# A change to a kernel

A Trainium2 kernel in raw Bass. Each change is traced through the code before it is run; then its result is given, and at the end why.

## The inputs

From the reference program:

~~~python
kernel_name = 'mk_perceiver_d1_seqx_r8_4dff60'
~~~

The reference program's inputs, by name, type and shape:

~~~text
x: float32 [64, 64, 128]
ctx_1024: float32 [64, 128, 128]
L0_xattn_Wq: float32 [128, 128]
L0_xattn_bq: float32 [128]
L0_xattn_Wk: float32 [128, 128]
L0_xattn_bk: float32 [128]
L0_xattn_Wv: float32 [128, 128]
L0_xattn_bv: float32 [128]
L0_xattn_Wo: float32 [128, 128]
L0_xattn_bo: float32 [128]
L0_xattn_gamma: float32 [128]
L0_xattn_beta: float32 [128]
L0_attn_Wq: float32 [128, 128]
L0_attn_bq: float32 [128]
L0_attn_Wk: float32 [128, 128]
L0_attn_bk: float32 [128]
L0_attn_Wv: float32 [128, 128]
L0_attn_bv: float32 [128]
L0_attn_Wo: float32 [128, 128]
L0_attn_bo: float32 [128]
L0_ffn_shared_w1: float32 [512, 128]
L0_ffn_shared_w2: float32 [128, 512]
L0_ffn_experts_w1: float32 [8, 512, 128]
L0_ffn_experts_w2: float32 [8, 128, 512]
L0_ffn_gate_w: float32 [8, 128]
~~~

## The kernel

This version passes the check below. Parts that the changes do not touch are left out, as marked.

~~~python
import numpy as np
import concourse.bass as bass
from concourse import mybir
from contextlib import ExitStack
F32 = mybir.dt.float32
F16 = mybir.dt.float16
BF16 = mybir.dt.bfloat16
U32 = mybir.dt.uint32
I32 = mybir.dt.int32
ALU = mybir.AluOpType
ACT = mybir.ActivationFunctionType
AX = mybir.AxisListType
B, S, SK, D = 64, 64, 128, 128
HEADS = 16
HD = D // HEADS
P = 128
EPS = 1e-5
E, HID = 8, 512
XSCALE = float(HD) ** -0.5
ASCALE = float(D) ** -0.5
MASKED = -1e30
CONSTS = 57
NT = B * S // P
HALVES = 16
PAIRS = 2
CB = 4
GROUPS = 4
JH = 4
UNITS = PAIRS * GROUPS
VW = 2 * HD + 1
NE = E + 1
CH = HID // P
RING = 4
GT = 4
FG = NT // GT
EARLY = 3
BEFORE = 6
BT = 2
BR = BT * P
U_N = GT * P
BU = CH // 2
T = B * S
REGION = T + BR
ROW = D + 2
BLOCKS = -(-((2 * T + E * (BR - 1)) // BR) // 8) * 8
LB = 8
N0 = BEFORE * CH
N1 = N0 + BLOCKS * BU
NU = N1 + (FG - BEFORE) * CH
NOWHERE = 1 << 20
ROWS = ["xbq", "xbk", "xbv", "xbo", "abq", "abk", "abv", "abo", "gamma", "beta"]
MATS = ["xWq", "xWk", "xWv", "xWo", "aWq", "aWk", "aWv", "aWo"]
MISC = [("xnT", 0, 1, 0), ("lg", 0, 0, 0), ("qk", 0, -2, 1),
        ("v2", 1, -2, 0), ("s", 1, -2, 1),
        ("q", 2, 1, 0), ("oT", 2, -1, 1),
        ("ctxT", 3, 1, 0), ("y", 3, -1, 1),
        ("k", 4, 1, 0), ("rank", 4, 0, 0), ("pT", 4, -2, 1),
        ("v", 5, 1, 1), ("av", 5, -2, 0),
        ("x2T", 6, -3, 1), ("z", 6, -2, 0),
        ("x1T", 7, -1, 1)]
ONCE = ("lg", "rank")
GATE_STEPS = 9
PARTS = ((0, NT - 8), (NT - 8, NT))
PART_STEP = HALVES - 1
SENT = {PART_STEP: (0, 0, 0, 0, 0, 0, 1, 1), PART_STEP + 1: (2, 2, 2, 1, 0, 0, 3, 0), PART_STEP + 2: (0, 0, 4, 4, 4, 3, 0, 0)}
assert PARTS[0][1] <= 2 * (PART_STEP - 3)
WEIGHTS_FROM = HALVES * 8 + 2
LAG = 2
ON_POOL = (1, 4, 6)
WSCALE = 256.0
SLOT_OF = {n: s for n, s, _, _ in MISC}
def valid(h):
    return not isinstance(h, int) or 0 <= h < HALVES
def runs(name, h):
    return valid(h) and (name not in ONCE or isinstance(h, int) and h == PART_STEP)
def need(eng, sem, value):
    if not isinstance(value, int) or value > 0:
        eng.wait_ge(sem, value)
def perceiver(nc, x, ctx, mats, rows, sw1, sw2, ew1, ew2, gate_w, out):
    es = ExitStack()
    with es:
        def sb(name, shape, dt=F32):
            return es.enter_context(nc.sbuf_tensor(name, shape, dt))
        def sem(name):
            return es.enter_context(nc.semaphore(name))
        attention = ExitStack()
        def asb(name, shape, dt=F32):
            return attention.enter_context(nc.sbuf_tensor(name, shape, dt))
        x_all = sb("x_all", [P, NT, D])
        x2T_hi = sb("x2T_hi", [P, NT * P], F16)
        x2T_lo = sb("x2T_lo", [P, NT * P], F16)
        rows_of = sb("rows_of", [P, NT, 2, ROW])
        ident = sb("ident", [P, P])
        neg_ident = sb("neg_ident", [P, P], BF16)
        ones_row = sb("ones_row", [1, P])
        head_sel = sb("head_sel", [P, GROUPS, JH])
        head_mask = sb("head_mask", [P, JH])
        causal = sb("causal", [P, P])
        minus_half = sb("minus_half", [P, 2])
        eps2 = sb("eps2", [P, 2])
        scratch = sb("scratch", [P, 8])
        row_in = sb("row_in", [len(ROWS), D])
        row1 = sb("row1", [1, 4, D])
        vec = sb("vec", [P, len(ROWS) + E])
        bcast = sb("bcast", [P, 4, D])
# ... lines 106 to 110 left out
        before = sb("before", [P, P], F16)
# ... lines 112 to 119 left out
        wait_mark = sb("wait_mark", [P, 1])
        w_in = sb("w_in", [P, 4, CH, P])
        W1_hi = sb("W1_hi", [P, NE * HID], F16)
        W1_lo = sb("W1_lo", [P, NE * HID], F16)
# ... lines 124 to 157 left out
        WT = asb("WT", [P, len(MATS), D])
# ... lines 159 to 177 left out
        OT = asb("OT", [P, 2 * P])
# ... lines 179 to 186 left out
        QT = asb("QT", [P, 2 * P])
        KT = asb("KT", [P, 2 * P])
# ... lines 189 to 196 left out
        AT = asb("AT", [P, 2 * P])
# ... lines 198 to 206 left out
        listed = nc.dram_tensor("listed", (E * REGION + BR, ROW), F32).ap()
        results = nc.dram_tensor("results", (2 * T, D), F32).ap()
        bank = [es.enter_context(nc.psum_tensor(f"bank{n}", [P, 512], F32)) for n in range(8)]
# ... lines 210 to 213 left out
        XB = {n: X_ps[b] for n, _, _, b in MISC}
# ... lines 215 to 225 left out
        ev = {n: sem(f"ev_{n}") for n in SLOT_OF}
# ... lines 227 to 232 left out
        LN = ["x", "y", "x1", "x2"]
# ... lines 234 to 245 left out
        picked, placed, padded = sem("picked"), sem("placed"), sem("padded")
        table, tables_ready = sem("table"), sem("tables_ready")
        row_step, rows_full, block_seen = sem("row_step"), sem("rows_full"), sem("block_seen")
        listed_done = sem("listed_done")
# ... lines 250 to 259 left out
        def two_tiles(h):
            return slice(2 * h, 2 * h + 2) if isinstance(h, int) else bass.ds(h * 2, 2)
        def one_tile(h, t):
            return slice(2 * h + t, 2 * h + t + 1) if isinstance(h, int) else bass.ds(h * 2 + t, 1)
        def half_cols(h):
            return slice(2 * P * h, 2 * P * (h + 1)) if isinstance(h, int) else bass.ds(h * (2 * P), 2 * P)
        def most_steps(eng, step):
            for h in range(-2, 4):
                step(h, h % 2)
            with eng.Fori(2, (HALVES - 2) // 2) as i:
                step(i * 2, 0)
                step(i * 2 + 1, 1)
            for h in range(HALVES - 2, HALVES + 2):
                step(h, h % 2)
        def beside(h, s):
            return s if isinstance(h, int) and h == PART_STEP else None
        def weights_at(h, s):
            n = h * UNITS + s - WEIGHTS_FROM if isinstance(h, int) else -1
            slots = (HALVES + 2) * UNITS - WEIGHTS_FROM
            twice = 2 * NE - slots
            if not 0 <= n < slots:
                return range(0)
            n2 = n - (slots - twice)
            return range(n, n + 1) if n2 < 0 else range(slots - twice + 2 * n2, slots - twice + 2 * n2 + 2)
        def low_of(h, s):
            if s in ON_POOL:
                return p_lo_pool, h * len(ON_POOL) + ON_POOL.index(s) + 1
            others = [n for n in range(UNITS) if n not in ON_POOL]
            return p_lo_dve, h * len(others) + others.index(s) + 1
        def low_part(eng, h, s):
            eng.wait_ge(p_hi_done, UNITS * h + s + 1)
            need(eng, v_done, UNITS * h + s - 3)
            eng.tensor_tensor(p_lo[:, s % 4, :], p32[:, s % 2, :], p_hi[:, s % 4, :],
                              ALU.subtract).then_inc(low_of(h, s)[0], 1)
        def bank_free(eng, name, h):
            at = [n for n, *_ in MISC].index(name)
            own = MISC[at][3]
            for back in list(range(at - 1, -1, -1)) + list(range(len(MISC) - 1, at, -1)):
                n, _, rel, b = MISC[back]
                hh = h + rel - (1 if back > at else 0)
                if b == own and runs(n, hh):
                    eng.wait_ge(ev[n], 1 if n in ONCE else (hh + 1) * (2 if n == "z" else 1))
                    return
        def one(n):
            return slice(n, n + 1) if isinstance(n, int) else bass.ds(n, 1)
        @block.sync
        def _(sp):
            for n, m in enumerate(mats):
                sp.dma_start(mat_in[:, n, :], m).then_inc(mats_in, 16)
            def load(h, r):
                tiles = two_tiles(h)
                batches = slice(CB * h, CB * h + CB) if isinstance(h, int) else bass.ds(h * CB, CB)
                need(sp, x_in, 16 * h)
                sp.dma_start(x_all[:, tiles, :], x_v[:, tiles, :]).then_inc(x_in, 16)
                need(sp, mm["ctxT"], h - 1)
                need(sp, ctx_loaded, 16 * h)
                sp.dma_start(ctx_in[:, r, :, :],
                             ctx_v[:, batches, :]).then_inc(ctx_loaded, 16)
# ... lines 318 to 339 left out
            def fetch(i):
                for b in range(LB):
                    need(sp, scattered[b % RING], i * (32 * LB // RING) + 32 * (b // RING - 1))
                    first = sp.value_load(row0[0:1, one(i * LB + b)], min_val=0, max_val=E * REGION)
                    sp.dma_start(xrow[b][:, :, :], listed[bass.ds(first, BR), :].rearrange("(a p) d -> p a d", p=P)
                                 ).then_inc(loaded[b], 16)
# ... lines 346 to 356 left out
            for g in range(FG):
                tiles = slice(g * GT, g * GT + GT)
                sp.wait_ge(routed_added, g + 1)
                if g >= BEFORE:
                    sp.wait_ge(y_done, BEFORE + BLOCKS + g - BEFORE + 1)
                sp.dma_start(out_v[:, tiles, :], x_all[:, tiles, :]).then_inc(stored, 16)
            sp.wait_ge(stored, 16 * FG)
        @block.gpsimd
        def _(pool):
# ... lines 366 to 409 left out
            def root(n, h):
                i = LN.index(n)
                pool.wait_ge(stat[n], h * 4 + 4)
                need(pool, normed[n], h * 2)
                pool.tensor_tensor(vpe[:, i, :], mv[:, i, :, 1], eps2[:, :], ALU.add).then_inc(vpe_done[n], 1)
                pool.wait_ge(vpe_done[n], h + 1)
                pool.tensor_tensor(rstd[:, i, :], vpe[:, i, :], minus_half[:, :], ALU.pow).then_inc(rstd_done[n], 1)
            def send(part, m):
                t0, t1 = PARTS[part]
                n, t = m // (t1 - t0), t0 + m % (t1 - t0)
                if m == 0:
                    pool.wait_ge(rows_full, t1 // 2)
                if t == t0:
                    pool.wait_ge(placed, 2 * part + 1 + n)
                pool.indirect_dma_start(out=listed[:, :], out_offset=bass.IndirectOffsetOnAxis(ap=row_no[:, n, t:t + 1], axis=0),
                                        in_=rows_of[:, t, n, :], in_offset=None).then_inc(listed_done, 16)
            sent = [0]
            def step(h, r):
                for s in range(UNITS):
                    for m in range(SENT[h][s] if isinstance(h, int) and h in SENT else 0):
                        send(0, sent[0])
                        sent[0] += 1
                    back, hb = (s - 1) % UNITS, h if s else h - 1
                    if back in ON_POOL and valid(hb):
                        low_part(pool, hb, back)
                    if s == 2 and valid(h + 2):
                        root("x", h + 2)
                    if s == 3 and valid(h + 1):
                        pool.wait_ge(q_ready, h + 2)
                        pool.wait_ge(ev["q"], h + 2)
                        need(pool, qm_lo_ready, h + 1)
                        pool.tensor_tensor(q_lo[:, :], q32[:, :], q_hi[:, :], ALU.subtract).then_inc(qlo_full, 1)
                        pool.wait_ge(qlo_full, h + 2)
                        need(pool, t_done, UNITS * h)
                        pool.tensor_tensor(qm_lo[1 - r][:, :, :, :],
                                           q_lo[:, :].rearrange("p (b q) -> p b q", q=S).unsqueeze(2).broadcast_to([P, CB, JH, S]),
                                           head_mask[:, :].unsqueeze(1).unsqueeze(3).broadcast_to([P, CB, JH, S]),
                                           ALU.mult).then_inc(qm_lo_ready, 1)
                    if s == 4 and valid(h - 1):
                        root("y", h - 1)
                        pool.wait_ge(normed["y"], (h - 1) * 2 + 2)
                        pool.tensor_tensor(yg[:, :, :], yn[:, :, :],
                                           bcast[:, 2:3, :].broadcast_to([P, 2, D]), ALU.mult).then_inc(yg_done, 1)
                        pool.wait_ge(yg_done, h)
                        pool.wait_ge(xb_done, h)
                        need(pool, x2_done, (h - 2) * 2)
                        need(pool, normed["x1"], (h - 2) * 2)
                        pool.tensor_tensor(x1[1 - r][:, :, :], yg[:, :, :], xb[:, :, :], ALU.add).then_inc(x1_done, 1)
                    if s == 5 and valid(h - 1):
                        root("x1", h - 1)
                        pool.wait_ge(x1_done, h)
                        pool.tensor_tensor(x1b[1 - r][:, :, :], x1[1 - r][:, :, :],
                                           bcast[:, 1:2, :].broadcast_to([P, 2, D]), ALU.add).then_inc(x1b_done, 1)
                    if s == 0 and valid(h - 3):
                        root("x2", h - 3)
                    if s == 7 and valid(h):
                        pool.wait_ge(x_in, (h + 1) * 16)
                        need(pool, x1_done, h)
                        pool.tensor_tensor(xb[:, :, :], x_all[:, two_tiles(h), :],
                                           bcast[:, 3:4, :].broadcast_to([P, 2, D]), ALU.add).then_inc(xb_done, 1)
# ... lines 470 to 476 left out
            def scatter(i):
                for b in range(LB):
                    pool.wait_ge(y_done, i * LB + BEFORE + b + 1)
                    need(pool, block_seen, i * LB + b)
                    pool.tensor_tensor(wait_mark[:, :], eps2[:, 0:1], eps2[:, 0:1], ALU.add).then_inc(block_seen, 1)
                    for t in range(BT):
                        pool.indirect_dma_start(out=results[:, :],
                                                out_offset=bass.IndirectOffsetOnAxis(ap=xrow[b][:, t, D:D + 1].bitcast(U32), axis=0),
                                                in_=y_sb[b % RING][:, t, :], in_offset=None,
                                                bounds_check=2 * T - 1, oob_is_err=False).then_inc(scattered[b % RING], 16)
# ... lines 487 to 494 left out
        def _(act):
# ... lines 496 to 507 left out
            def col(name):
                n = ROWS.index(name)
                return vec[:, n:n + 1]
            def weights_hi(n):
                act.wait_ge(wt_pe, n + 1)
                dst = (W1_hi, W2_hi)[n % 2]
                act.activation(dst[:, n // 2 * HID:n // 2 * HID + HID], W_ps[n % 4][:, :], ACT.Copy, scale=WSCALE).then_inc(wt_hi, 1)
            def second_weight(part):
                tiles = slice(*PARTS[part])
                act.wait_ge(gate_step, GATE_STEPS * part + 1)
                act.activation(gtmp[:, tiles], g12[:, tiles, 0], ACT.Exp).then_inc(gate_exp, 1)
            def evacuate(name, h, dst, src, func=ACT.Copy, **kw):
                act.wait_ge(mm[name], h + 1)
                act.activation(dst, src, func, **kw).then_inc(ev[name], 1)
            def step(h, r):
                a, b, c, d = h + 1, h - 1, h - 2, h - 3
                for s in range(UNITS):
# ... lines 525 to 544 left out
                    if s == 1 and valid(c):
                        need(act, mm["av"], c)
                        evacuate("v2", c, V2[:, :, :], XB["v2"][:, 0:2 * P])
                    if s == 2 and valid(a):
                        act.wait_ge(mm["q"], a + 1)
                        need(act, qm_lo_ready, a)
                        need(act, qm_hi_ready, JH * a)
                        act.activation(q32[:, :], XB["q"][:, 0:2 * P], ACT.Identity, bias=col("xbq")).then_inc(q_ready, 1)
                        act.activation(q_hi[:, :], XB["q"][:, 0:2 * P], ACT.Identity,
                                       bias=col("xbq")).then_inc(ev["q"], 1)
                    if s == 2 and valid(b):
                        need(act, mm["y"], b)
                        evacuate("oT", b, OT[:, :], XB["oT"][:, 0:2 * P])
                    if s == 3 and valid(a):
                        need(act, mm["v"], a)
                        evacuate("ctxT", a, cT[:, :], XB["ctxT"][:, :])
                    if s == 3 and valid(c):
                        act.wait_ge(nbias_done, c + 1)
                        need(act, mm["pT"], c)
                        for t in range(2):
                            act.activation(P2[:, t, :], sm[:, t, :], ACT.Exp, bias=nbias[:, t:t + 1], scale=ASCALE,
                                           accum_out=rs[:, t:t + 1]).then_inc(p2_done, 1)
                    if s == 3 and valid(d):
                        act.wait_ge(normed["x2"], 2 * d + 2)
                        for t in range(2):
                            last = act.activation(rows_of[:, one_tile(d, t), :, 0:D].rearrange("p t n d -> p (t n) d"),
                                                  x2n[:, t:t + 1, :].broadcast_to([P, 2, D]), ACT.Copy)
                        last.then_inc(rows_full, 1)
                    if s == 4 and valid(a):
                        act.wait_ge(mm["k"], a + 1)
                        need(act, t_done, UNITS * (a - 1))
                        act.activation(k_hi[1 - r][:, :], XB["k"][:, :], ACT.Identity, bias=col("xbk")).then_inc(k_hi_ready, 1)
                    if s == 4 and valid(c):
                        need(act, mm["av"], c)
                        evacuate("pT", c, P2T[:, :], XB["pT"][:, 0:2 * P])
                    if s == 5 and valid(a):
                        act.wait_ge(mm["v"], a + 1)
                        need(act, v_done, UNITS * (a - 1))
                        act.activation(V_hi[1 - r][:, :, 0:2 * HD], XB["v"][:, :].rearrange("p (n w) -> p n w", w=2 * HD),
                                       ACT.Copy).then_inc(v_hi_ready, 1)
                    if s == 5 and valid(c):
                        need(act, mm["z"], c)
                        evacuate("av", c, AT[:, :], XB["av"][:, 0:2 * P])
                    if s == 6 and valid(d):
                        act.wait_ge(mm["x2T"], d + 1)
                        act.activation(x2T_hi[:, half_cols(d)], XB["x2T"][:, 0:2 * P], ACT.Copy).then_inc(x2T_hi_done, 1)
                    if s == 7 and valid(b):
                        need(act, mm["v2"], b)
                        evacuate("x1T", b, x1T_sb[:, :], XB["x1T"][:, 0:2 * P])
                    if beside(h, s) == 2:
                        second_weight(0)
                    for n in weights_at(h, s):
                        weights_hi(n)
            def unit(n, k):
                act.wait_ge(u_done, n + 1)
                need(act, hlo_done, n - RING + 1)
                act.activation(h32[k % RING][:, :], U_ps[k % RING][:, :], ACT.Silu, scale=1.0 / WSCALE).then_inc(silu_done, 1)
                act.wait_ge(silu_done, n + 1)
                need(act, d_done, n - RING + 1)
                act.activation(h_hi[k % RING][:, :], h32[k % RING][:, :], ACT.Copy).then_inc(hhi_done, 1)
            def block_in(j, b):
                act.wait_ge(xT_pe, j + 1)
                if not isinstance(j, int) or j > 1:
                    act.wait_ge(u_done, j * BU + (N0 - 2 * BU + BU))
                act.activation(xT_hi[b % 2][:, :], X_ps[b % 2][:, 0:BR], ACT.Copy).then_inc(xT_hi_done, 1)
            def routed(i, end):
                for b in range(LB):
                    for q in range(BU):
                        unit(i * (LB * BU) + N0 + b * BU + q, b * BU + q)
                        if q == 0 and not (end and b == LB - 1):
                            block_in(i * LB + b + 1, b + 1)
            most_steps(act, step)
            for n in range(EARLY * CH):
                unit(n, n)
            step(HALVES + 2, 0)
            second_weight(1)
            for n in range(EARLY * CH, N0):
                unit(n, n)
                if n == N0 - BU:
                    block_in(0, 0)
            routed(0, False)
            with act.Fori(1, BLOCKS // LB - 1) as i:
                routed(i, False)
            routed(BLOCKS // LB - 1, True)
            for n in range(N1, NU):
                unit(n, n)
        @block.vector
        def _(dve):
            dve.wait_ge(consts_pool, CONSTS)
            dve.tensor_reduce(head_mask[:, :], head_sel[:, :, :].rearrange("p a j -> p j a"), AX.X,
                              ALU.add).then_inc(setup_dve, 1)
            dve.tensor_scalar(neg_ident[:, :], ident[:, :], -1.0, None, ALU.mult).then_inc(setup_dve, 1)
            dve.wait_ge(setup_ev, 3)
            dve.tensor_scalar(gate_hi[:, :], gateT, WSCALE, None, ALU.mult).then_inc(gate_split, 1)
            dve.wait_ge(gate_split, 1)
            dve.scalar_tensor_tensor(gate_lo[:, :], gateT, WSCALE, gate_hi[:, :], ALU.mult, ALU.subtract).then_inc(gate_split, 1)
            dve.wait_ge(setup_ev, 4)
            dve.wait_ge(setup_pe, 5)
            dve.tensor_tensor(bcast[:, 0:2, :], bcast[:, 0:2, :],
                              X_ps[0][:, 0:2 * D].rearrange("p (n d) -> p n d", d=D), ALU.add).then_inc(setup_dve, 1)
            def statistics(n, h, src):
                i = LN.index(n)
                need(dve, normed[n], h * 2)
                dve.memset(scratch[:, 2 * i:2 * i + 1], 0.0)
                for t in range(2):
                    dve.bn_stats(st[:, i, t, :], src[:, t, :]).then_inc(stat[n], 1)
                dve.wait_ge(stat[n], h * 4 + 2)
                dve.memset(scratch[:, 2 * i + 1:2 * i + 2], 0.0)
                for t in range(2):
                    dve.bn_aggr(mv[:, i, t, :], st[:, i, t, :]).then_inc(stat[n], 1)
            def normalise(n, h, src, dst):
                i = LN.index(n)
                dve.wait_ge(rstd_done[n], h + 1)
                dve.wait_ge(stat[n], h * 4 + 4)
                for t in range(2):
                    dve.tensor_scalar(dst[:, t, :], src[:, t, :], mv[:, i, t, 0:1], rstd[:, i, t:t + 1],
                                      ALU.subtract, ALU.mult).then_inc(normed[n], 1)
            def weights_lo(n):
                dve.wait_ge(wt_hi, n + 1)
                part = slice(n // 2 * HID, n // 2 * HID + HID)
                dve.scalar_tensor_tensor((W1_lo, W2_lo)[n % 2][:, part], W_ps[n % 4][:, :], WSCALE, (W1_hi, W2_hi)[n % 2][:, part],
                                         ALU.mult, ALU.subtract).then_inc(wt_lo, 1)
            def route(part, stage):
                t0, t1 = PARTS[part]
                nt = t1 - t0
                tiles = slice(t0, t1)
                base = GATE_STEPS * part
                logs = 2 * (PARTS[0][1] - PARTS[0][0]) * part
                if stage == 0:
                    dve.wait_ge(mm["lg"], part + 1)
                    dve.tensor_scalar(lg[:, tiles, :], G_ps[:, t0 * E:t1 * E].rearrange("p (t e) -> p t e", e=E),
                                      1.0 / WSCALE, None, ALU.mult).then_inc(ev["lg"], 1)
                    dve.wait_ge(ev["lg"], part + 1)
                    for t in range(t0, t1):
                        dve.max(top[:, t, :], lg[:, t, :]).then_inc(lg_ev, 1)
                if stage == 1:
                    dve.wait_ge(lg_ev, logs + nt)
                    dve.tensor_tensor(g12[:, tiles, 0], top[:, tiles, 1], top[:, tiles, 0], ALU.subtract).then_inc(gate_step, 1)
                    for t in range(t0, t1):
                        dve.max_index(idx[:, t, :], top[:, t, :], lg[:, t, :]).then_inc(lg_ev, 1)
                    dve.wait_ge(lg_ev, logs + 2 * nt)
                    dve.tensor_copy(idxf[:, tiles, :], idx[:, tiles, 0:2]).then_inc(gate_step, 1)
                if stage == 2:
                    dve.wait_ge(gate_exp, part + 1)
                    dve.tensor_scalar(g12[:, tiles, 1], gtmp[:, tiles], 1.0, None, ALU.add).then_inc(gate_step, 1)
                    dve.wait_ge(gate_step, base + 3)
                    dve.reciprocal(g12[:, tiles, 0], g12[:, tiles, 1]).then_inc(gate_step, 1)
                    dve.wait_ge(gate_step, base + 4)
                    dve.tensor_tensor(g12[:, tiles, 1], g12[:, tiles, 0], gtmp[:, tiles], ALU.mult).then_inc(gate_step, 1)
# ... lines 694 to 706 left out
                if stage == 5:
                    dve.wait_ge(mm["rank"], part + 1)
                    dve.tensor_tensor(row_at[:, tiles, :], R_ps[:, t0 * E:t1 * E].rearrange("p (t e) -> p t e", e=E),
                                      region[:, :].unsqueeze(1).broadcast_to([P, nt, E]), ALU.add).then_inc(ev["rank"], 1)
                    if part == 1:
                        dve.tensor_copy(load[:, :], R_ps[0:1, NT * E:NT * E + E]).then_inc(table, 1)
                    dve.wait_ge(ev["rank"], part + 1)
                    for n in range(2):
                        need(dve, row_step, 4 * part + 2 * n)
# ... lines 716 to 734 left out
            def step(h, r):
                a, b, c, d = h + 1, h - 1, h - 2, h - 3
                for s in range(UNITS):
# ... lines 738 to 746 left out
                    back, hb = (s - 1) % UNITS, h if s else h - 1
                    if back not in ON_POOL and valid(hb):
                        low_part(dve, hb, back)
                    if s == 1 and valid(c):
# ... lines 751 to 795 left out
                    if s == 5 and valid(a):
                        dve.wait_ge(v_hi_ready, a + 1)
                        dve.tensor_tensor(V_lo[1 - r][:, :, 0:2 * HD], XB["v"][:, :].rearrange("p (n w) -> p n w", w=2 * HD),
                                          V_hi[1 - r][:, :, 0:2 * HD], ALU.subtract).then_inc(ev["v"], 1)
                    if s == 5 and valid(b):
                        dve.wait_ge(x1_done, b + 1)
                        statistics("x1", b, x1[1 - r])
                    if s == 6 and valid(b):
                        need(dve, mm["x1T"], b)
                        normalise("x1", b, x1[1 - r], x1n)
                    if s == 6 and valid(d):
                        dve.wait_ge(x2T_hi_done, d + 1)
                        dve.tensor_tensor(x2T_lo[:, half_cols(d)], XB["x2T"][:, 0:2 * P],
                                          x2T_hi[:, half_cols(d)], ALU.subtract).then_inc(ev["x2T"], 1)
                    if s == 6 and valid(c):
                        dve.wait_ge(mm["z"], c + 1)
                        dve.wait_ge(rrs_done, c + 1)
                        dve.wait_ge(x1b_done, c + 1)
                        for t in range(2):
                            last = dve.scalar_tensor_tensor(x_all[:, one_tile(c, t), :].rearrange("p t d -> p (t d)"),
                                                            XB["z"][:, t * P:t * P + P],
                                                            rrs[:, t:t + 1], x1b[r][:, t, :], ALU.mult, ALU.add)
                            last.then_inc(x2_done, 1)
                    if s == 7 and valid(h + 2):
                        dve.wait_ge(mm["xnT"], h + 2)
                        normalise("x", h + 2, x_all[:, two_tiles(h + 2), :], xn)
                    if s == 7 and valid(c):
                        dve.wait_ge(x2_done, 2 * c + 2)
                        statistics("x2", c, x_all[:, two_tiles(c), :])
                    if beside(h, s) is not None and s < 6:
                        route(0, s)
                    for n in weights_at(h, s):
                        weights_lo(n)
            def unit(n, k):
                dve.wait_ge(hhi_done, n + 1)
                need(dve, d_done, n - RING + 1)
                dve.tensor_tensor(h_lo[k % RING][:, :], h32[k % RING][:, :], h_hi[k % RING][:, :],
                                  ALU.subtract).then_inc(hlo_done, 1)
            def block_in(j, b):
                dve.wait_ge(xT_hi_done, j + 1)
                dve.tensor_tensor(xT_lo[b % 2][:, :], X_ps[b % 2][:, 0:BR], xT_hi[b % 2][:, :],
                                  ALU.subtract).then_inc(xT_lo_done, 1)
            def block_out(i, b):
                dve.wait_ge(d_done, i * (LB * BU) + N0 + b * BU + BU)
                need(dve, scattered[b % RING], i * (32 * LB // RING) + 32 * (b // RING))
                for t in range(BT):
                    last = dve.tensor_scalar(y_sb[b % RING][:, t, :], Y_ps[b % 2][:, t * D:t * D + D],
                                             xrow[b][:, t, D + 1:D + 2], None, ALU.mult)
                last.then_inc(y_done, 1)
            def shared_out(g):
                dve.wait_ge(d_done, (g + 1) * CH if g < BEFORE else N1 + (g - BEFORE + 1) * CH)
                tiles = x_all[:, g * GT:g * GT + GT, :]
                dve.scalar_tensor_tensor(tiles, Y_ps[g % 2][:, :].rearrange("p (t d) -> p t d", d=D), 1.0 / WSCALE, tiles,
                                         ALU.mult, ALU.add).then_inc(y_done, 1)
            def routed_in(g):
                buf = yt[g % 2]
                if g % 2 == 0:
                    dve.wait_ge(yt_summed, g // 2 + 1)
                else:
                    dve.wait_ge(yt_loaded[1], 32 * (g // 2 + 1))
                    dve.tensor_tensor(buf[:, 0, :, :], buf[:, 0, :, :], buf[:, 1, :, :], ALU.add).then_inc(odd_summed, 1)
                    dve.wait_ge(odd_summed, g // 2 + 1)
                dve.wait_ge(y_done, g + 1 + (BLOCKS if g >= BEFORE else 0))
                tiles = x_all[:, g * GT:g * GT + GT, :]
                dve.tensor_tensor(tiles, tiles, buf[:, 0, :, :], ALU.add).then_inc(routed_added, 1)
            def routed(i, first, end):
                for b in range(LB):
                    for q in range(BU):
                        unit(i * (LB * BU) + N0 + b * BU + q, b * BU + q)
                        if q == 0:
                            if not (end and b == LB - 1):
                                block_in(i * LB + b + 1, b + 1)
                            if first and b == 0:
                                shared_out(BEFORE - 1)
                            else:
                                block_out(i if b else i - 1, (b - 1) % LB)
            def shared_before(first, end):
                for n in range(first, end):
                    unit(n, n)
                    if n == N0 - BU:
                        block_in(0, 0)
                    if n % CH == 0 and n > 0:
                        shared_out(n // CH - 1)
            most_steps(dve, step)
            shared_before(0, EARLY * CH)
            step(HALVES + 2, 0)
            for stage in range(6):
                route(1, stage)
            dve.wait_ge(table, 1)
            dve.tensor_tensor(fill[:, :, :], load[:, :].unsqueeze(2).broadcast_to([1, E, T // BR]),
                              fills[:, :].unsqueeze(1).broadcast_to([1, E, T // BR]), ALU.is_gt).then_inc(table, 1)
            dve.tensor_tensor(pad0[:, :], load[:, :], region[0:1, :], ALU.add).then_inc(tables_ready, 1)
            dve.wait_ge(table, 2)
            dve.tensor_reduce(nblocks[:, :], fill[:, :, :], AX.X, ALU.add).then_inc(table, 1)
            dve.wait_ge(table, 3)
            dve.tensor_tensor(t88[:, :, :], nblocks[:, :].unsqueeze(1).broadcast_to([1, E, E]), upto[:, :, :],
                              ALU.mult).then_inc(table, 1)
            dve.wait_ge(table, 4)
            dve.tensor_reduce(last_block[:, :], t88[:, :, :], AX.X, ALU.add).then_inc(table, 1)
            dve.wait_ge(table, 5)
            dve.tensor_tensor(passed[:, :, :], block_no[:, :].unsqueeze(2).broadcast_to([1, BLOCKS + 1, E]),
                              last_block[:, :].unsqueeze(1).broadcast_to([1, BLOCKS + 1, E]), ALU.is_ge).then_inc(table, 1)
            dve.wait_ge(table, 6)
            dve.tensor_reduce(b_exp[:, :], passed[:, :, :], AX.X, ALU.add).then_inc(table, 1)
            dve.tensor_tensor(t408[:, :, :], passed[:, :, :], nblocks[:, :].unsqueeze(1).broadcast_to([1, BLOCKS + 1, E]),
                              ALU.mult).then_inc(table, 1)
            dve.wait_ge(table, 8)
            dve.tensor_reduce(b_first[:, :], t408[:, :, :], AX.X, ALU.add).then_inc(table, 1)
            dve.tensor_scalar(w_col[:, :], b_exp[:, :], float(HID), None, ALU.mult).then_inc(tables_ready, 1)
            dve.wait_ge(table, 9)
            dve.tensor_tensor(b_row[:, :], block_no[:, :], b_first[:, :], ALU.subtract).then_inc(table, 1)
            dve.wait_ge(table, 10)
            dve.tensor_scalar(b_first[:, :], b_exp[:, :], float(REGION), None, ALU.mult).then_inc(table, 1)
            dve.wait_ge(table, 11)
            dve.scalar_tensor_tensor(b_row[:, :], b_row[:, :], float(BR), b_first[:, :], ALU.mult, ALU.add).then_inc(table, 1)
            dve.wait_ge(table, 12)
            dve.tensor_scalar(row0[:, :], b_row[:, :], float(E * REGION), None, ALU.min).then_inc(tables_ready, 1)
            shared_before(EARLY * CH, N0)
            routed(0, True, False)
            with dve.Fori(1, BLOCKS // LB - 1) as i:
                routed(i, False, False)
            routed(BLOCKS // LB - 1, False, True)
            adds = {N1 + CH + 1: (0, 1), N1 + CH + 2: (2, 3), N1 + CH + 3: (4, 5, 6)}
            for n in range(N1, NU):
                unit(n, n)
                if n == N1:
                    block_out(BLOCKS // LB - 1, LB - 1)
                elif (n - N1) % CH == 0:
                    shared_out(BEFORE + (n - N1) // CH - 1)
                for g in adds.get(n, ()):
                    routed_in(g)
            shared_out(FG - 1)
            routed_in(FG - 1)
        @block.tensor
        def _(pe):
            pe.wait_ge(consts_pool, CONSTS)
            pe.wait_ge(mats_in, 16 * len(MATS))
            for n in range(2):
                for m in range(4):
                    last = pe.transpose(X_ps[n][:, m * P:m * P + P], mat_in[:, 4 * n + m, :], ident[:, :])
                last.then_inc(setup_pe, 1)
            pe.wait_ge(rows_in, 16 * (len(ROWS) + 4))
            pe.wait_ge(gate_loaded, 16)
            pe.wait_ge(setup_ev, 1)
            nv = len(ROWS)
            pe.transpose(X_ps[0][:, 0:nv], row_in[:, :], ident[0:nv, 0:nv])
            pe.transpose(X_ps[0][:, nv:nv + E], gate_in[:, :], ident[0:E, 0:E]).then_inc(setup_pe, 1)
            pe.wait_ge(setup_ev, 2)
            pe.matmul(X_ps[1][:, :], ones_row[:, :], row1[:, :, :], start=True, stop=True).then_inc(setup_pe, 1)
            pe.wait_ge(setup_ev, 3)
            for n, (bv, wo) in enumerate((("xbv", "xWo"), ("abv", "aWo"))):
                c = ROWS.index(bv)
                last = pe.matmul(X_ps[0][:, n * D:n * D + D], vec[:, c:c + 1].broadcast_to([P, P]),
                                 WT[:, MATS.index(wo), :], start=True, stop=True)
            last.then_inc(setup_pe, 1)
            pe.wait_ge(setup_ev, 4)
            pe.wait_ge(setup_dve, 3)
            def W(name):
                return WT[:, MATS.index(name), :]
            def shared_bank(name, h):
                x = XB[name]
                if name == "xnT":
                    pe.wait_ge(normed["x"], 2 * h + 2)
                    for t in range(2):
                        last = pe.transpose(x[:, t * P:t * P + P], xn[:, t, :], ident[:, :])
                if name == "ctxT":
                    pe.wait_ge(ctx_loaded, 16 * h + 16)
                    for b in range(CB):
                        last = pe.transpose(x[:, b * P:b * P + P], ctx_in[:, parity["a"], b, :], ident[:, :])
                if name == "q":
                    pe.wait_ge(ev["xnT"], h + 1)
                    last = pe.matmul(x[:, 0:2 * P], W("xWq"), xnT_sb[:, :], start=True, stop=True)
                if name == "k":
                    pe.wait_ge(ev["ctxT"], h + 1)
                    last = pe.matmul(x[:, :], W("xWk"), cT[:, :], start=True, stop=True)
                if name == "v":
                    for b in range(CB):
                        last = pe.matmul(x[:, b * D:b * D + D], cT[:, b * SK:b * SK + SK], W("xWv"), start=True, stop=True)
                if name == "oT":
                    pe.wait_ge(norm_done, 2 * h + 2)
                    for t in range(2):
                        last = pe.transpose(x[:, t * P:t * P + P],
                                            O_tok[:, t, :, :, :].rearrange("p t o d -> p (t o d)"), ident[:, :])
                if name == "y":
                    pe.wait_ge(ev["oT"], h + 1)
                    for t in range(2):
                        last = pe.matmul(x[:, t * D:t * D + D], OT[:, t * P:t * P + P], W("xWo"), start=True, stop=True)
                if name == "x1T":
                    pe.wait_ge(normed["x1"], 2 * h + 2)
                    for t in range(2):
                        last = pe.transpose(x[:, t * P:t * P + P], x1n[:, t, :], ident[:, :])
# ... lines 987 to 1017 left out
            def logits(part):
                for t in range(*PARTS[part]):
                    for n, (xx, g) in enumerate(((x2T_hi, gate_hi), (x2T_hi, gate_lo), (x2T_lo, gate_hi))):
                        last = pe.matmul(G_ps[:, t * E:t * E + E], xx[:, t * P:t * P + P], g[:, :],
                                         start=(n == 0), stop=(n == 2))
                last.then_inc(mm["lg"], 1)
            def ranks(part):
# ... lines 1025 to 1032 left out
                if part == 1:
                    pe.matmul(R_ps[:, t0 * E:t1 * E], ones16[:, :], per_tile[:, 0:1, :].broadcast_to([P, t1 - t0, E]),
                              start=False, stop=True)
                    for n in range(2):
                        last = pe.matmul(R_ps[:, NT * E:NT * E + E], ones16[:, :], per_tile[:, n, :],
                                         start=(n == 0), stop=(n == 1))
                last.then_inc(mm["rank"], 1)
            def weights(n):
                pe.wait_ge(w_loaded[n % 4], 16 * (n // 4 + 1))
                need(pe, wt_lo, n - 3)
                if n < 4:
                    pe.wait_ge(max_done, UNITS * HALVES)
                    pe.wait_ge(norm_done, PAIRS * HALVES)
                for c in range(CH):
                    last = pe.transpose(W_ps[n % 4][:, c * P:c * P + P], w_in[:, n % 4, c, :], ident[:, :])
                last.then_inc(wt_pe, 1)
            def step(h, r):
                parity["a"] = 1 - r
                for s in range(UNITS):
# ... lines 1052 to 1104 left out
                        last.then_inc(v_done, 1)
                    for name, slot, rel, _ in MISC:
                        if slot == s and runs(name, h + rel):
                            bank_free(pe, name, h)
                            if name == "lg":
                                pe.wait_ge(gate_split, 2)
                                pe.wait_ge(ev["x2T"], PARTS[0][1] // 2)
                                logits(0)
                            elif name == "rank":
                                ranks(0)
                            else:
                                shared_bank(name, h + rel)
                    for n in weights_at(h, s):
                        weights(n)
            def up(n, k, w, xx, width):
                need(pe, silu_done, n - RING + 1)
                for c in range(U_N // width):
                    for m, (ww, part) in enumerate(((W1_hi, 0), (W1_hi, 1), (W1_lo, 0))):
                        last = pe.matmul(U_ps[k % RING][:, c * width:c * width + width], ww[:, w(c)], xx[part],
                                         start=(m == 0), stop=(m == 2))
                last.then_inc(u_done, 1)
            def down(n, k, w, y, width, first, end):
                pe.wait_ge(hhi_done, n + 1)
                pe.wait_ge(hlo_done, n + 1)
                chunks, tiles = U_N // width, width // P
                for c in range(chunks):
                    for t in range(tiles):
                        cols = slice(c * width + t * P, c * width + t * P + P)
                        for m, (hh, ww) in enumerate(((h_hi, W2_hi), (h_hi, W2_lo), (h_lo, W2_hi))):
                            last = pe.matmul(y[:, t * D:t * D + D], hh[k % RING][:, cols], ww[:, w(c)],
                                             start=(first and c == 0 and t == 0 and m == 0),
                                             stop=(end and c == chunks - 1 and t == tiles - 1 and m == 2))
                last.then_inc(d_done, 1)
            def shared_up(n):
                g, c = (n // CH) if n < N0 else BEFORE + (n - N1) // CH, n % CH
                tokens = slice(g * GT * P, (g + 1) * GT * P)
                up(n, n, lambda _: slice(E * HID + c * P, E * HID + c * P + P), (x2T_hi[:, tokens], x2T_lo[:, tokens]), U_N)
            def shared_down(n):
                g, c = (n // CH) if n < N0 else BEFORE + (n - N1) // CH, n % CH
                if c == 0:
                    need(pe, y_done, g - 1 + (BLOCKS if n >= N1 else 0))
                down(n, n, lambda _: slice(E * HID + c * P, E * HID + c * P + P), Y_ps[g % 2], U_N, c == 0, c == CH - 1)
            def block_rows(j, b, i):
                need(pe, xT_lo_done, j - 1)
                pe.wait_ge(loaded[b % LB], (i + b // LB) * 16 + 16)
                for t in range(BT):
                    last = pe.transpose(X_ps[b % 2][:, t * P:t * P + P], xrow[b % LB][:, t, 0:D], ident[:, :])
                last.then_inc(xT_pe, 1)
            def weights_of(j):
                return pe.value_load(w_col[0:1, one(j)], min_val=0, max_val=E * HID)
            def routed_up(i, b, q, col):
                j = i * LB + b
                if q == 0:
                    pe.wait_ge(xT_hi_done, j + 1)
                    pe.wait_ge(xT_lo_done, j + 1)
                up(i * (LB * BU) + N0 + b * BU + q, b * BU + q, lambda c: bass.ds(col + (q * BU + c) * P, P),
                   (xT_hi[b % 2][:, :], xT_lo[b % 2][:, :]), BR)
            def routed_down(i, b, q, col):
                if q == 0:
                    pe.wait_ge(y_done, i * LB + BEFORE + b - 1)
                down(i * (LB * BU) + N0 + b * BU + q, b * BU + q, lambda c: bass.ds(col + (q * BU + c) * P, P),
                     Y_ps[b % 2], BR, q == 0, q == BU - 1)
            def routed(i, end):
                col = weights_of(i * LB)
                for b in range(LB):
                    final = end and b == LB - 1
                    ahead = None if final else weights_of(i * LB + b + 1)
                    for q in range(BU):
                        if final:
                            shared_up(N1 + q)
                        else:
                            routed_up(i, b + 1, q, ahead)
                        if q == 0 and not (end and b >= LB - 2):
                            block_rows(i * LB + b + 2, b + 2, i)
                        routed_down(i, b, q, col)
                    col = ahead
            def shared_before(first, end):
                for n in range(first, end):
                    if n < N0 - BU:
                        shared_up(n + BU)
                    else:
                        if n == N0 - BU:
                            pe.wait_ge(tables_ready, 2)
                            ahead = weights_of(0)
                        routed_up(0, 0, n - (N0 - BU), ahead)
                    if n == N0 - 2 * BU:
                        pe.wait_ge(table, 1)
                        pe.wait_ge(ev["rank"], 2)
                        block_rows(0, 0, 0)
                    if n == N0 - BU:
                        block_rows(1, 1, 0)
                    shared_down(n)
            most_steps(pe, step)
            pe.wait_ge(exp_done, UNITS * HALVES)
            pe.wait_ge(wt_lo, 2 * NE)
            for n in range(BU):
                shared_up(n)
            shared_before(0, EARLY * CH)
            step(HALVES + 2, 0)
            for name in ("x2T", "x1T", "z"):
                pe.wait_ge(ev[name], HALVES)
            logits(1)
            ranks(1)
            shared_before(EARLY * CH, N0)
            routed(0, False)
            with pe.Fori(1, BLOCKS // LB - 1) as i:
                routed(i, False)
            routed(BLOCKS // LB - 1, True)
            for n in range(N1, NU):
                if n + BU < NU:
                    shared_up(n + BU)
                shared_down(n)
    return nc
_NAMES = {"xWq": "L0_xattn_Wq", "xWk": "L0_xattn_Wk", "xWv": "L0_xattn_Wv", "xWo": "L0_xattn_Wo",
          "aWq": "L0_attn_Wq", "aWk": "L0_attn_Wk", "aWv": "L0_attn_Wv", "aWo": "L0_attn_Wo",
          "xbq": "L0_xattn_bq", "xbk": "L0_xattn_bk", "xbv": "L0_xattn_bv", "xbo": "L0_xattn_bo",
          "abq": "L0_attn_bq", "abk": "L0_attn_bk", "abv": "L0_attn_bv", "abo": "L0_attn_bo",
          "gamma": "L0_xattn_gamma", "beta": "L0_xattn_beta"}
def kernel(**inputs):
    import concourse.bacc as bacc
    from concourse.bass_utils import run_bass_kernel_spmd
    nc = bacc.Bacc("TRN2", target_bir_lowering=False, num_devices=1)
    arrays, aps = {}, {}
    for name, a in inputs.items():
        a = np.ascontiguousarray(a)
        arrays["in_" + name] = a
        aps[name] = nc.dram_tensor("in_" + name, a.shape, mybir.dt.from_np(a.dtype), kind="ExternalInput").ap()
    out = nc.dram_tensor("out_0", (B, S, D), F32, kind="ExternalOutput").ap()
    perceiver(nc, aps["x"], aps["ctx_1024"], [aps[_NAMES[n]] for n in MATS], [aps[_NAMES[n]] for n in ROWS],
              aps["L0_ffn_shared_w1"], aps["L0_ffn_shared_w2"], aps["L0_ffn_experts_w1"],
              aps["L0_ffn_experts_w2"], aps["L0_ffn_gate_w"], out)
    r = run_bass_kernel_spmd(nc, [arrays], core_ids=[0])
    return r.results[0]["out_0"]
~~~

## The check

Each version is built for the chip and then run in the instruction-level simulator with its race detector on. The run must end, and the outputs must be finite and agree with the reference within bounds. A version can fail by a data race, a semaphore race, a deadlock, NaN or inf, wrong values, a read of memory that it has not written, or a refusal by the build. The simulator fills memory that was never written with NaN and refuses most reads of bytes that still belong to an earlier tile.

## Change 1, to the kernel above

~~~diff
--- before.py
+++ after.py
@@ -33,8 +33,8 @@
 RING = 4
 GT = 4
 FG = NT // GT
-EARLY = 3
-BEFORE = 6
+EARLY = 2
+BEFORE = 4
 BT = 2
 BR = BT * P
 U_N = GT * P
~~~

### Trace

1. The diff has one hunk.
 - `EARLY = 3` becomes 2: it moves the split between `shared_before(0, EARLY * CH)` and `shared_before(EARLY * CH, N0)` on Act, DVE and PE.
 - `BEFORE = 6` becomes 4: it alters `N0`, `N1`, the group numbers in `shared_up`, `shared_down` and `shared_out`, and every wait on `y_done`, `u_done` and `d_done` that uses these numbers.

2. Constants. CH = 4, BU = 2, FG = 8, BLOCKS = (8192 + 2040) // 256 = 39, rounded up to a multiple of 8: 40.
 - Before: N0 = 24, N1 = 24 + 80 = 104, NU = 104 + 2·4 = 112.
 - After: N0 = 16, N1 = 96, NU = 96 + 4·4 = 112.
 - The groups that run after the blocks are now 4, 5, 6 and 7 instead of 6 and 7.

3. EARLY: does PE read x2T columns not yet made? The early part is n = 0..7 with `shared_up(n + BU)`, so up to n = 9, group 2, tiles 8..11. The earlier `logits(0)` is preceded by `pe.wait_ge(ev["x2T"], PARTS[0][1] // 2)`, i.e. 12 halves or tiles 0..23, so these tiles are covered. The later part, n = 8..15, follows `pe.wait_ge(ev[name], HALVES)`.

4. EARLY: do the three engines still meet? PE's last early `shared_down(7)` waits for hlo_done 8, which DVE's early `unit(7, 7)` gives. The run-ahead `shared_up(9)` needs silu_done 6, which Act has by unit 5. The first late `shared_down(8)` has g = 2 and needs y_done 1, given by `shared_out(0)` at DVE's n = 4. The hooks at n = 12 (`N0 - 2 * BU`) and n = 14 (`N0 - BU`) both lie in 8..15 on all engines that use them. This split holds.

5. Ring and bank parity. N0 = 16 and N1 = 96 are multiples of 4, so `k % RING` agrees between shared units and block units. Group 3 uses `Y_ps[1]`; block 0 uses `Y_ps[0]` after y_done ≥ 0 + 4 + 0 − 1 = 3, so `shared_out(2)` has emptied it. Middle trip, block 20: i = 2, b = 4, y_done ≥ 16 + 4 + 4 − 1 = 23, which is block 18 out. Group 4 after the blocks needs 4 − 1 + 40 = 43, so block 38 has left `Y_ps[0]`. These waits scale with BEFORE.

6. The DVE tail: does it also scale? The table is `adds = {N1 + CH + 1: (0, 1), N1 + CH + 2: (2, 3), N1 + CH + 3: (4, 5, 6)}`, now keys 101, 102 and 103. Its tuples are literals. `routed_in(g)` waits `dve.wait_ge(y_done, g + 1 + (BLOCKS if g >= BEFORE else 0))`.
 Under the old value only g = 6 of the table had the BLOCKS term: 47, against 6 + 40 + 1 = 47 after `shared_out(6)` at N1 + 4. That closed. Under the new value g = 4, 5 and 6 need 45, 46 and 47.

7. Count y_done by hand on the new DVE stream.
 - shared_out(0), (1), (2) at n = 4, 8, 12; shared_out(3) in `routed(0, True, False)`: 4.
 - block_out 0..38 within the routed loops: 43. At n = 96 `block_out(BLOCKS // LB - 1, LB - 1)`: 44.
 - n = 100: `shared_out(BEFORE + 1 - 1)` = shared_out(4): 45.
 - n = 101: routed_in(0), (1) need 1 and 2. n = 102: routed_in(2), (3) need 3 and 4.
 - n = 103: routed_in(4) needs 45 and is met. routed_in(5) needs 46.
 shared_out(5) stands at n = 104, after this wait in the same stream; shared_out(6) stands at n = 108.

8. Can another engine raise y_done to 46? The printed increments are `.then_inc(y_done, 1)` in `block_out` and `shared_out`, both called only by DVE. Pool, PE and SP only wait on it. The Trainium skill's VectorE material describes a strict in-order queue (the PSUM page says ScalarE/VectorE/GpSimdE queues are strict FIFO), so n = 104 cannot overtake the wait. DVE blocks for ever at n = 103; SP's `sp.wait_ge(routed_added, g + 1)` with g = 5 can then never be met, so SP never reaches `stored` 16·8.

9. Remaining places. Pool's `scatter` waits i·8 + 4 + b + 1, first 5 and last 44, both reached before the stall. SP's store wait for g ≥ 4 is 45 + g − 4, consistent in itself. Parts of SP's and Pool's tail (yt loads, `listed` sends) and of `ranks`, `route` and `step` are left out; they are not needed for the count of y_done by its printed writers.

10. Weighing: early split, bank parity and block waits close. The fixed tuple (4, 5, 6) leaves DVE waiting on its own later increment, on every schedule. No earlier race was found on the printed lines. The forecast is a deadlock near the end of the kernel.

Verdict before the run: it deadlocks (chance of passing: 3 in 100).

### Result

The version deadlocked.

~~~text
DeadlockException: Deadlock detected!
simulate(): machine quiescent with 36 timeline(s) still parked — deadlock:
  core 0 I-11243: parked on SemWait { wait: SyncWait { sync_type: semaphore, id: 199, ant_name: Some("hlo_done"), wait_mode: sem_ge_imm, wait_value: Some(105), wait_reg: None }, receive_overhead_ns: 29 }
  core 0 I-11388: parked on SemWait { wait: SyncWait { sync_type: semaphore, id: 96, ant_name: Some("barrier_Pool_Activation_PE_DVE_SP_gather"), wait_mode: sem_ge_imm, wai
~~~

## Trying a fix

Step 7 found it. PE's `down(104)` is parked on `hlo_done` 105, while DVE has stopped after `unit(103, 103)` in `routed_in(5)`; the message is cut before DVE's wait. `adds` has to place groups 5 and 6 after `shared_out(5)` and `shared_out(6)`.

~~~diff
--- before.py
+++ after.py
@@ -916,5 +916,6 @@
                 routed(i, False, False)
             routed(BLOCKS // LB - 1, False, True)
-            adds = {N1 + CH + 1: (0, 1), N1 + CH + 2: (2, 3), N1 + CH + 3: (4, 5, 6)}
+            adds = {N1 + CH + 1: (0, 1), N1 + CH + 2: (2, 3), N1 + CH + 3: (4,),
+                    N1 + 2 * CH + 1: (5,), N1 + 3 * CH + 1: (6,)}
             for n in range(N1, NU):
                 unit(n, n)
~~~

`routed_in(4)` at 103 needs y_done 45, group 5 at 105 needs 46 from n = 104, group 6 at 109 needs 47 from n = 108, and group 7 follows `shared_out(7)`, which gives 48. The order 0 to 7 stays, so `yt` parity and `routed_added` keep their meaning. The main risk is a left-out wait in the SP or Pool tail that assumes the old group split; the printed counts all close. Chance of passing: 88 in 100.

The patched version passed the check.

The run confirms that the patched version ends and agrees with the reference, with both new constants kept; it was not run on a chip. The patch cures the fault: the two late groups now wait for increments already made. Deriving `adds` from `BEFORE` would serve too. The forecast's left-out wait was a guess, and the run met none that stopped it.

## Why change 1 failed

The deciding rule is the code's own: an in-order stream cannot pass a wait that only a later instruction of the same stream meets. Before the change `BEFORE` kept groups 4 and 5 free of the `BLOCKS` term, and the two groups that carried it, 6 in `adds` and 7 after the loop, each followed their own `shared_out`. A chip would hang too; the Trainium skill's page "Debugging Trainium Hangs" lists unsatisfiable semaphore waits as a cause.

The trace in hindsight. Step 1 has one harmless slip: Act has no `shared_before`; its split lies in two plain loops over `unit`. Steps 6 and 7 decided it, and their counts hold.

Step 8 took the printed increments as all of them although lines are left out; the runs bear that reading out. The patched version keeps `EARLY = 2` and `BEFORE = 4` and passes, so the early split, parity and block waits of steps 3 to 5 hold under the check as well.

To carry over. When a constant that divides work before and after a loop changes, recount every hand-written schedule keyed to it: each wait must be met by increments that stand earlier in the waiting engine's own stream, or by those of another engine or a DMA that do not themselves depend on that wait being passed.
